# A change to a kernel

A Trainium2 kernel in raw Bass. Each change is traced through the code before it is run; then its result is given, and at the end why.

## The inputs

From the reference program:

~~~python
kernel_name = 'mk_pixart_resid_d1_seqx_r8_f84a0d'
~~~

The reference program's inputs, by name, type and shape:

~~~text
x: float32 [16, 64, 256]
ctx_2048: float32 [16, 64, 256]
itok_B_779_1933: int32 [16]
L0_ffn_ln_w: float32 [256]
L0_ffn_ff_ln_w: float32 [256]
L0_ffn_wq: float32 [256, 2048]
L0_ffn_wk: float32 [256, 512]
L0_ffn_wv: float32 [256, 512]
L0_ffn_wo: float32 [2048, 256]
L0_ffn_gate_w: float32 [256, 8]
L0_ffn_w1: float32 [8, 256, 896]
L0_ffn_w3: float32 [8, 256, 896]
L0_ffn_w2: float32 [8, 896, 256]
~~~

## The kernel

This version passes the check below. Parts that the changes do not touch are left out, as marked.

~~~python
from contextlib import ExitStack
import math
import concourse.bass as bass
from concourse import mybir
F32 = mybir.dt.float32
F32R = mybir.dt.float32r
I32 = mybir.dt.int32
ALU = mybir.AluOpType
ACT = mybir.ActivationFunctionType
AX = mybir.AxisListType
U32 = mybir.dt.uint32
P = 128
B, S, D = 16, 64, 256
NP = B // 2
AH, AD = 8, 8
J, HH = 4, 2
TERMS = 3
KR = 1 + TERMS * AD
H, KVH, HD = 16, 4, 128
KT = D // P
GROUPS = H // KVH + 1
QKV = (H + 2 * KVH) * HD
B_SCALE = 1.0 / math.sqrt(HD)
MASKED = -1e30
LOADS_B = 10 + NP
E, FF = 8, 896
FT = FF // P
FA = 512
TA = FA // P
TOKENS = B * S
N_SLOTS = 2 * TOKENS // P + E - 1
REGION = TOKENS // P
BLOCKS = (E + 1) * REGION
CONSTS = dict(expert=(E,), region_row=(E,), steps=(E, REGION - 1), upto=(E, E), slot=(N_SLOTS,),
              per_expert=(3, E - 1), start=(4, N_SLOTS), store=(2, N_SLOTS))
R_STEPS = 11
EARLY = NP - 2
TABLE_STEPS = 18
ZEROED = 11 + 2 * J
A_SCALE = 1.0 / (math.sqrt(64) * math.log(20))
EPS = 1e-5
def const_table(np):
    odd = np.arange(E - 1) % 2
    t = dict(
        expert=np.arange(E), region_row=np.arange(E) * REGION * P,
        steps=np.broadcast_to(np.arange(1, REGION) * P, (E, REGION - 1)),
        upto=np.tril(np.ones((E, E))), slot=np.arange(N_SLOTS),
        per_expert=np.stack([1 - 2 * odd, 48 * odd, 48 * (1 - odd) * (np.arange(E - 1) > 0)]),
        start=np.stack([np.zeros(N_SLOTS), np.full(N_SLOTS, 48), np.full(N_SLOTS, 48), np.arange(N_SLOTS)]),
        store=16 * np.stack([np.arange(N_SLOTS) % 2 == b for b in range(2)]))
    flat = np.concatenate([t[k].reshape(-1) for k in CONSTS]).astype(np.float32)
    return np.broadcast_to(flat, (P, flat.size))
def const_at(name):
    at = 0
    for key, shape in CONSTS.items():
        n = math.prod(shape)
        if key == name:
            return at, at + n
        at += n
    return 0, at
RING_H, RING_L, RING_P, RING_O, RING_T, RING_USES = 0, 1, 2, 6, 10, 15
def ring_at(t, use):
    return 1 + GROUPS + RING_USES * t + use
def ahead(p, b, k):
    return p + (b + k) // 2, (b + k) % 2
def pixart_layer(nc, x, ctx_in, k_length, ln_w, ff_ln_w, wq, wk, wv, wo, gate_w, w1, w3, w2,
                 ident, upper, rope, causal, consts, out):
    ctx = ExitStack()
    with ctx:
        def sb(name, shape, dt=F32):
            return ctx.enter_context(nc.sbuf_tensor(name, shape, dt))
        def sem(name):
            return ctx.enter_context(nc.semaphore(name))
# ... lines 74 to 76 left out
        qk_dram = nc.dram_tensor("qk_split", [3, B, HH, J, AD, TERMS, D], F32, kind="Internal").ap()
        xg_dram = nc.dram_tensor("expert_rows", [BLOCKS * P, D], F32, kind="Internal").ap()
# ... lines 79 to 110 left out
        seen = sb("seen", [P, E])
# ... lines 112 to 135 left out
        def cview(name, pattern=None, **kw):
            a, b = const_at(name)
            v = cst[:, a:b]
            return v.rearrange(pattern, **kw) if pattern else v
        stage = ctx.enter_context(ExitStack())
        def tmp(name, shape, dt=F32):
            return stage.enter_context(nc.sbuf_tensor(name, shape, dt))
        ctx_all, qn = tmp("ctx_all", [P, NP, D]), tmp("qn", [P, NP, D])
        q_hi, k_hi, k_lo = (tmp(n, [P, NP, D], F32R) for n in ("q_hi", "k_hi", "k_lo"))
        q_lo = qn[:].bitcast(F32R)
        p_t = [tmp(f"p_t{i}", [P, 2, J, HH, D]) for i in range(2)]
# ... lines 147 to 153 left out
        rstd = tmp("rstd", [P, NP])
        v_t = tmp("v_t", [P, 2, B, AH, AD + 1])
        q_b = [tmp(f"q_b{i}", [P, HH, D], F32R) for i in range(2)]
        k_1 = [tmp(f"k_1{i}", [P, HH, J, D], F32R) for i in range(2)]
        k_2 = [tmp(f"k_2{i}", [P, HH, J, D], F32R) for i in range(2)]
        q_m = [tmp(f"q_m{i}", [P, HH, D], F32R) for i in range(2)]
        v_b = [tmp(f"v_b{i}", [P, 2, AH, 32]) for i in range(2)]
        negmax = [tmp(f"negmax{i}", [P, 2, HH, P]) for i in range(2)]
        o_s = tmp("o_s", [P, HH, D])
        rsum = tmp("rsum", [P, HH, 2, J])
# ... lines 164 to 202 left out
        psum = ctx.enter_context(nc.psum_tensor("psum", [P, 8, 512], F32))
# ... lines 204 to 207 left out
        ps_ot = psum[:, 6, 0:D]
        ps_o = psum[:, 7, :].rearrange("p (h q) -> p h q", h=HH)
        ps_proj = [psum[:, i, :] for i in range(2)]
        ps_ring = [psum[:, i, :] for i in (2, 3, 6)]
        ps_sc = psum[:, 4:6, :].rearrange("p b (h k) -> p (b h) k", k=S)
        ps_wo = psum[:, 7, 0:D]
        ps_lg = psum[:, 7, D:D + E]
        ps_pos = psum[:, 7, D + E:D + 2 * E]
        ps_h = [[psum[:, 2 * part + m, :] for m in range(2)] for part in range(2)]
        ps_gt = [psum[:, 4 + part, :] for part in range(2)]
        ps_xt = psum[:, 6, 0:KT * P]
        ps_y = psum[:, 7, 0:D]
        ld_w, filled, cleared, pr_zero = sem("ld_w"), sem("filled"), sem("cleared"), sem("pr_zero")
        bst_ok, var_ok, rstdb_ok, xr_ok, sq_ok, msv_ok, rms_ok = (sem(n) for n in (
            "bst_ok", "var_ok", "rstdb_ok", "xr_ok", "sq_ok", "msv_ok", "rms_ok"))
        hb_ok, ring_ok, ring_free, proj_ok, proj_free = (sem(n) for n in (
            "hb_ok", "ring_ok", "ring_free", "proj_ok", "proj_free"))
        rope_mul, rope_ok, sc_ok, masked_ok, smax_ok, sub_ok, exps_ok, ssum_ok, srec_ok, pr_ok = (sem(n) for n in (
            "rope_mul", "rope_ok", "sc_ok", "masked_ok", "smax_ok", "sub_ok", "exps_ok", "ssum_ok", "srec_ok", "pr_ok"))
        wo_ok, x2_ok, sum_ok, sq2_ok, msv2_ok, rms2_ok, h2_ok = (sem(n) for n in (
            "wo_ok", "x2_ok", "sum_ok", "sq2_ok", "msv2_ok", "rms2_ok", "h2_ok"))
        lg_ok, pos_ok, routed, sent, total_ok, table_ok, e21_ok = (sem(n) for n in (
            "lg_ok", "pos_ok", "routed", "sent", "total_ok", "table_ok", "e21_ok"))
        ld_e = [sem(f"ld_e{i}") for i in range(2)]
        xt_ok, xst_ok, hid_ok, silu_ok, g_ok, gt_ok, gts_ok, y_ok, ys_ok = (sem(n) for n in (
            "xt_ok", "xst_ok", "hid_ok", "silu_ok", "g_ok", "gt_ok", "gts_ok", "y_ok", "ys_ok"))
        ld_xs = [sem(f"ld_xs{i}") for i in range(2)]
        wr_y = [sem(f"wr_y{i}") for i in range(2)]
        got = [sem(f"got{t}") for t in range(NP)]
        ld_wq, whi_ok, wlo_ok, hlo_ok = (sem(n) for n in ("ld_wq", "whi_ok", "wlo_ok", "hlo_ok"))
        wlo_kv, stores_ok = sem("wlo_kv"), sem("stores_ok")
        mix_ok, placed, gates_ok, seen_ok = sem("mix_ok"), sem("placed"), sem("gates_ok"), sem("seen_ok")
        ld_x, ld_ctx, ld_c, ld_k = sem("ld_x"), sem("ld_ctx"), sem("ld_c"), sem("ld_k")
        zeroed = sem("zeroed")
        stats, veps_ok, rstd_ok, qn_ok = sem("stats"), sem("veps_ok"), sem("rstd_ok"), sem("qn_ok")
        qhi_ok, qlo_ok, khi_ok, klo_ok = sem("qhi_ok"), sem("qlo_ok"), sem("khi_ok"), sem("klo_ok")
        klen_ok, klog_ok, s_ok = sem("klen_ok"), sem("klog_ok"), sem("s_ok")
        vt_ps, vt_ok = sem("vt_ps"), sem("vt_ok")
        wr_q, wr_k = ([sem(f"{n}{i}") for i in range(2)] for n in ("wr_q", "wr_k"))
        ld_q = [sem(f"ld_q{i}") for i in range(2)]
        ld_k1 = [sem(f"ld_k1{i}") for i in range(2)]
        ld_k2 = [sem(f"ld_k2{i}") for i in range(2)]
        vb_ok, os_ok, t_ok = sem("vb_ok"), sem("os_ok"), sem("t_ok")
        s1_ok, max_ok, maxt_ok, qm_ok = sem("s1_ok"), sem("max_ok"), sem("maxt_ok"), sem("qm_ok")
        s2_ok, exp_ok, pv_ok, rsum_ok, aout_ok = sem("s2_ok"), sem("exp_ok"), sem("pv_ok"), sem("rsum_ok"), sem("aout_ok")
        ot_ok, x1_ok, wr_out = sem("ot_ok"), sem("x1_ok"), sem("wr_out")
        def write_term(queue, w, t, src, tiles, done):
            for b in range(2):
                dst = qk_dram[w].rearrange("(p b) h j d t c -> b t (h j d) p c", b=2)[b, t]
                queue.dma_start(dst[:, tiles, :], src[b * S:(b + 1) * S, tiles, :].bitcast(F32)).then_inc(done, 16)
        block = ctx.enter_context(nc.Block())
        @block.sync
        def _(sp):
            sp.dma_start(x_all[:], x_rows).then_inc(ld_x, 16)
            sp.dma_start(ctx_all[:], ctx_rows).then_inc(ld_ctx, 16)
            for b in range(2):
                src = k_length.rearrange("(o p b) -> b o p", o=1, b=2)[b].broadcast_to([S, NP])
                with nc.allow_non_contiguous_dma(reason="16 lengths"):
                    sp.dma_start(klen_i[b * S:(b + 1) * S, :], src).then_inc(ld_k, 16)
            sp.dma_start(idn[:], ident).then_inc(ld_c, 16)
            first = slice(0, 2)
            sp.wait_ge(khi_ok, 1)
            write_term(sp, 2, 0, k_hi, first, wr_k[0])
            write_term(sp, 2, 1, k_hi, first, wr_k[0])
            sp.wait_ge(qhi_ok, 1)
            write_term(sp, 1, 0, q_hi, first, wr_q[0])
            write_term(sp, 1, 2, q_hi, first, wr_q[0])
            sp.wait_ge(klo_ok, 1)
            write_term(sp, 2, 2, k_lo, first, wr_k[0])
            sp.wait_ge(qlo_ok, 1)
            write_term(sp, 1, 1, q_lo, first, wr_q[0])
            sp.wait_ge(zeroed, ZEROED)
            sp.wait_ge(wr_k[0], 2 * TERMS * 16)
            sp.wait_ge(wr_q[0], 2 * TERMS * 16)
            def load_q(p, b):
                n = 2 * p + b
                for j in range(J):
                    src = qk_dram[1, bass.ds(n, 1), :, j].rearrange("o h d t c -> (o d t) h c")
                    sp.dma_start(q_b[b][32 * j + 1:32 * j + KR, :, :].bitcast(F32), src).then_inc(ld_q[b], 16)
            def load_k(p, b, dst, done):
                n = 2 * p + b
                for j in range(J):
                    src = qk_dram[2, bass.ds(n, 1), :, j].rearrange("o h d t c -> (o d t) h c")
                    sp.dma_start(dst[b][32 * j + 1:32 * j + KR, :, j, :].bitcast(F32), src).then_inc(done[b], 16)
            for n in range(2):
                load_q(0, n)
                load_k(0, n, k_1, ld_k1)
                load_k(0, n, k_2, ld_k2)
            def load_tile(p):
                for b in range(2):
                    n = 2 * p + b
                    sp.wait_ge(s1_ok, 4 * n + 4)
                    sp.wait_ge(zeroed, ZEROED)
                    load_k(p + 1, b, k_1, ld_k1)
                    sp.wait_ge(qm_ok, n + 1)
                    sp.wait_ge(qhi_ok, 1)
                    load_q(p + 1, b)
                    sp.wait_ge(s2_ok, 8 * (n + 1))
                    sp.wait_ge(qlo_ok, 1)
                    load_k(p + 1, b, k_2, ld_k2)
            load_tile(0)
            sp.wait_ge(wr_k[1], 2 * TERMS * 16)
            sp.wait_ge(wr_q[1], 2 * TERMS * 16)
            with sp.Fori(1, NP - 1) as p:
                load_tile(p)
            sp.wait_ge(cleared, 16 * NP)
            sp.wait_ge(sent, 2 * NP * 16)
            sp.wait_ge(table_ok, TABLE_STEPS)
            def slot_block(s):
                return sp.value_load(tab[0:1, 3, s], min_val=0, max_val=BLOCKS - 1)
            def load_rows(i, b, block):
                sp.dma_start(xs[b][:].rearrange("p (o d) -> p o d", o=1),
                             xg_blocks[:, bass.ds(block, 1), :]).then_inc(ld_xs[b], 16)
            def store_rows(i, b, block):
                sp.wait_ge(ys_ok, 2 * i + b + 1)
                if b == 0:
                    sp.wait_ge(cleared, 16 * NP)
                else:
                    sp.wait_ge(zeroed, ZEROED)
                sp.dma_start(xg_blocks[:, bass.ds(block, 1), :],
                             y_s[b][:].rearrange("p (o d) -> p o d", o=1)).then_inc(wr_y[b], 16)
            for b in range(2):
                load_rows(0, b, slot_block(slice(b, b + 1)))
            with sp.Fori(0, (N_SLOTS - 3) // 2) as i:
                for b in range(2):
                    s = 2 * i + b
                    following = slot_block(bass.ds(s + 2, 1))
                    this = slot_block(bass.ds(s, 1))
                    sp.wait_ge(xt_ok, s + 1)
                    load_rows(i + 1, b, following)
                    store_rows(i, b, this)
            for s in range(N_SLOTS - 3, N_SLOTS):
                if s + 2 < N_SLOTS:
                    following = slot_block(slice(s + 2, s + 3))
                    sp.wait_ge(xt_ok, s + 1)
                    load_rows(s // 2 + 1, s % 2, following)
                store_rows(s // 2, s % 2, slot_block(slice(s, s + 1)))
            for t in range(NP):
                sp.wait_ge(mix_ok, 2 * t + 2)
                sp.dma_start(out_rows[:, t, :], mix[:, t, :]).then_inc(wr_out, 16)
            sp.wait_ge(wr_out, NP * 16)
            for b in range(2):
                sp.wait_ge(wr_y[b], (N_SLOTS + 1 - b) // 2 * 16)
        @block.gpsimd
        def _(pool):
            nc.gpsimd.memset(zeros[:], 0.0).then_inc(filled, 1)
            nc.gpsimd.memset(mhalf[:], -0.5).then_inc(filled, 1)
            nc.gpsimd.memset(ones[:], 1.0).then_inc(filled, 1)
            nc.gpsimd.memset(seen[:], 0.0).then_inc(filled, 1)
            for i in range(2):
                nc.gpsimd.memset(q_b[i][:].bitcast(F32), 0.0).then_inc(zeroed, 1)
                nc.gpsimd.memset(k_1[i][:].bitcast(F32), 0.0).then_inc(zeroed, 1)
            nc.gpsimd.memset(k_2[0][:].bitcast(F32), 0.0).then_inc(zeroed, 1)
            pool.wait_ge(veps_ok, 1)
            pool.wait_ge(filled, 4)
            nc.gpsimd.tensor_tensor(rstd[:], veps[:], mhalf[:], ALU.pow).then_inc(rstd_ok, 1)
            nc.gpsimd.memset(v_t[:], 1.0).then_inc(zeroed, 1)
            nc.gpsimd.memset(k_2[1][:].bitcast(F32), 0.0).then_inc(zeroed, 1)
            for i in range(2):
                nc.gpsimd.memset(negmax[i][:], 0.0).then_inc(zeroed, 1)
                nc.gpsimd.memset(v_b[i][:], 0.0).then_inc(zeroed, 1)
            pool.wait_ge(zeroed, 11)
            for i in range(2):
                for j in range(J):
                    nc.gpsimd.memset(k_2[i][32 * j:32 * j + 1, :, j, :].bitcast(F32), 1.0).then_inc(zeroed, 1)
            pool.wait_ge(zeroed, ZEROED)
            pool.wait_ge(vt_ok, 8)
            def take_values(p, b, first=False):
                n = 2 * p + b
                if not first:
                    pool.wait_ge(pv_ok, n - 1)
                pool.wait_ge(zeroed, ZEROED)
                nc.gpsimd.tensor_copy(v_b[b][:, :, :, 0:AD + 1],
                                      v_t[:, :, bass.ds(n, 1), :, :].rearrange("p a o h d -> p a (o h) d")).then_inc(vb_ok, 1)
            take_values(0, 0, True)
            take_values(0, 1, True)
            pool.wait_ge(filled, 1)
            def load_part(p):
                heads = bass.ds(p * (H // NP) * HD, H // NP * HD)
                pool.dma_start(raw_q, wq.rearrange("(k p) n -> p k n", p=P)[:, :, heads]).then_inc(ld_wq, 16)
                heads = bass.ds(p * (H // NP), H // NP)
                pool.dma_start(wo_s[:, heads, :], wo.rearrange("(h p) n -> p h n", p=P)[:, heads, :]).then_inc(ld_w, 16)
            def clear_part(p):
                pool.dma_start(xg_blocks[:, bass.ds(p * (BLOCKS // NP), BLOCKS // NP), :],
                              zeros[:].rearrange("p (o d) -> p o d", o=1).broadcast_to([P, BLOCKS // NP, D])).then_inc(cleared, 16)
            others = slice(2, NP)
            pool.wait_ge(ld_k2[1], 16 * J)
            for t in range(TERMS):
                write_term(pool, 2, t, (k_hi, k_hi, k_lo)[t], others, wr_k[1])
            for t in range(TERMS):
                write_term(pool, 1, t, (q_hi, q_lo, q_hi)[t], others, wr_q[1])
            for dst, src in (
                    (gw[:], gate_w.rearrange("(k p) n -> p k n", p=P)),
                    (ffw[:], ff_ln_w.rearrange("(o d) -> o d", o=1).broadcast_to([P, D])),
                    (cos_sin[:], rope), (mask[:], causal), (upp[:], upper), (cst[:], consts)):
                pool.dma_start(dst, src).then_inc(ld_w, 16)
            with nc.allow_non_contiguous_dma(reason="256 weights, one per partition and tile"):
                for k in range(KT):
                    pool.dma_start(lnw[:, k:k + 1], ln_w.rearrange("(k p o) -> k p o", p=P, o=1)[k]).then_inc(ld_w, 16)
            pool.wait_ge(wr_k[1], 2 * TERMS * 16)
            pool.wait_ge(wr_q[1], 2 * TERMS * 16)
            for i, w in enumerate((wk, wv)):
                pool.dma_start(raw_kv[:, :, 512 * i:512 * i + 512], w.rearrange("(k p) n -> p k n", p=P)).then_inc(ld_w, 16)
            def part_of(w, p):
                return w[:, :, bass.ds(p * (H // NP) * HD, H // NP * HD)]
            def rest_of_part(p):
                pool.wait_ge(whi_ok, p + 1)
                pool.wait_ge(filled, 4)
                nc.gpsimd.tensor_tensor(part_of(wqkv_lo, p), raw_q, part_of(wqkv_hi, p).bitcast(F32),
                                        ALU.subtract).then_inc(wlo_ok, 1)
            def next_part(p):
                rest_of_part(p - 1)
                pool.wait_ge(wlo_ok, p)
                load_part(p)
# ... lines 422 to 430 left out
            def layernorm_roots(tiles, group):
                pool.wait_ge(var_ok, group)
                nc.gpsimd.tensor_tensor(rstd_b[:, tiles], var_b[:, tiles], mhalf[:, tiles], ALU.pow).then_inc(rstdb_ok, 1)
            def rms_roots(tiles, group):
                pool.wait_ge(msv_ok, group)
                nc.gpsimd.tensor_tensor(rms_b[:, tiles], msv_b[:, tiles], mhalf[:, tiles], ALU.pow).then_inc(rms_ok, 1)
            layernorm_roots(slice(0, EARLY), 1)
            next_part(NP - 2)
            take_values(NP - 1, 1)
            clear_part(NP - 1)
            next_part(NP - 1)
            rms_roots(slice(0, EARLY), 1)
            rest_of_part(NP - 1)
            for p in range(2):
                clear_part(p)
            pool.wait_ge(ot_ok, NP)
            nc.gpsimd.memset(pr[:], 0.0).then_inc(pr_zero, 1)
            layernorm_roots(slice(EARLY, NP), 2)
            def load_expert(e):
                i = e % 2
                for m, w in enumerate((w1, w3)):
                    pool.dma_start(w13[:, i, :, m, :], w[e].rearrange("(k p) f -> p k f", p=P)).then_inc(ld_e[i], 16)
                pool.dma_start(w2_s[:, i, :, :], w2[e].rearrange("(f p) d -> p f d", p=P)).then_inc(ld_e[i], 16)
            def add_rope(t, c):
                pool.wait_ge(rope_mul, 3 * (GROUPS * t + c + 1))
                heads = slice(4 * c, 4 * c + 4)
                nc.gpsimd.tensor_tensor(rc[:, heads, :], rc[:, heads, :], rs[:, c % 2], ALU.add).then_inc(rope_ok, 1)
            def send(t):
                pool.wait_ge(cleared, 16 * NP)
                pool.wait_ge(routed, R_STEPS * (t + 1))
                nc.gpsimd.tensor_tensor(seen[:], seen[:], chosen[:], ALU.add).then_inc(seen_ok, 1)
                for i in range(2):
                    nc.gpsimd.indirect_dma_start(
                        xg_dram, bass.IndirectOffsetOnAxis(dest[:, i:i + 1], 0), h2_b[:], None).then_inc(sent, 16)
            def inverse_root(t):
                pool.wait_ge(msv2_ok, t + 1)
                nc.gpsimd.tensor_tensor(rms2[:], msv2[:], mhalf[:, 0:1], ALU.pow).then_inc(rms2_ok, 1)
            def step(t):
                fixed = isinstance(t, int)
                if not fixed or t > 0:
                    inverse_root(t - 1)
                if not fixed or t < NP - 1:
                    for c in range(GROUPS):
                        add_rope(t + 1, c)
                if not fixed or t > 0:
                    send(t - 1)
            for c in range(GROUPS):
                add_rope(0, c)
            rms_roots(slice(EARLY, NP), 2)
            step(0)
            load_expert(0)
# ... lines 482 to 486 left out
            send(NP - 1)
            pool.wait_ge(table_ok, TABLE_STEPS)
            for e in range(2, E):
                done = pool.value_load(ends_i[0:1, e - 2:e - 1], min_val=1, max_val=N_SLOTS)
                pool.wait_ge(y_ok, done)
                nc.gpsimd.tensor_tensor(freed[:, e:e + 1], ones[:, 0:1], ones[:, 0:1], ALU.mult)
                load_expert(e)
            pool.wait_ge(stores_ok, 4)
            for b in range(2):
                done = pool.value_load(stores[0:1, b:b + 1], min_val=16, max_val=(N_SLOTS + 1) // 2 * 16)
                pool.wait_ge(wr_y[b], done)
                nc.gpsimd.tensor_tensor(freed[:, b:b + 1], ones[:, 0:1], ones[:, 0:1], ALU.mult)
            for t in range(NP):
                for i in range(2):
                    nc.gpsimd.indirect_dma_start(
                        yg[:, i, t, :], None, xg_dram, bass.IndirectOffsetOnAxis(dest_all[:, t, i:i + 1], 0)).then_inc(got[t], 16)
        @block.scalar
        def _(act):
# ... lines 505 to 508 left out
            act.wait_ge(qn_ok, NP)
            nc.scalar.activation(q_hi[:], qn[:], ACT.Copy).then_inc(qhi_ok, 1)
            for g in range(4):
                act.wait_ge(vt_ps, g + 1)
                act.wait_ge(zeroed, ZEROED)
                for half in range(2):
                    nc.scalar.copy(
                        v_t[:, half, 4 * g:4 * g + 4, :, 0:AD].rearrange("p b h d -> p (b h) d"),
                        psum[:, g, 256 * half:256 * half + 256].rearrange("p (n d) -> p n d", d=AD)).then_inc(vt_ok, 1)
            def exps(p, b, first):
                n = 2 * p + b
                if not first:
                    act.wait_ge(pv_ok, n - 1)
                for u in range(8):
                    khalf, j = u // 4, u % 4
                    act.wait_ge(s2_ok, 8 * n + u + 1)
                    nc.scalar.activation(
                        p_t[b][:, khalf, j, :, :],
                        ps_s2[u % 2].rearrange("p (h q) -> p h q", h=HH), ACT.Exp).then_inc(exp_ok, 1)
            def take_out(p, b):
                n = 2 * p + b
                act.wait_ge(pv_ok, n + 1)
                if not isinstance(n, int) or n > 0:
                    act.wait_ge(t_ok, n)
                nc.scalar.copy(o_s[:], ps_o).then_inc(os_ok, 1)
            exps(0, 0, True)
            exps(0, 1, True)
            def part_of(w, p):
                return w[:, :, bass.ds(p * (H // NP) * HD, H // NP * HD)]
            def round_part(p):
                act.wait_ge(ld_wq, 16 * (p + 1))
                act.wait_ge(filled, 4)
                nc.scalar.activation(part_of(wqkv_hi, p), raw_q, ACT.Copy).then_inc(whi_ok, 1)
            act.wait_ge(wr_k[1], 2 * TERMS * 16)
            act.wait_ge(wr_q[1], 2 * TERMS * 16)
            with act.Fori(1, NP) as p:
                for b in range(2):
# ... lines 546 to 548 left out
            def squares(tiles):
                for t in tiles:
                    act.wait_ge(xr_ok, t + 1)
                    if t:
                        act.wait_ge(sq_ok, t)
                    nc.scalar.activation(sq[:], xr_all[:, t, :], ACT.Square, accum_out=ms_b[:, t:t + 1]).then_inc(sq_ok, 1)
# ... lines 555 to 559 left out
            def take_h(t, at, last_inc=1):
                act.wait_ge(ring_ok, at + 1)
                for k in range(KT):
                    i = nc.scalar.activation(h_hi[:, k, :], ps_ring[0][:, P * k:P * k + P], ACT.Copy,
                                             scale=lnw[:, k:k + 1])
                i.then_inc(ring_free, last_inc)
            def take_proj(t, c):
                act.wait_ge(proj_ok, (GROUPS + 1) * t + c + 1)
                nc.scalar.copy(raw[:, 4 * c:4 * c + 4, :].rearrange("p h d -> p (h d)"),
                               ps_proj[c % 2]).then_inc(proj_free, 1)
            def take_v(t):
                act.wait_ge(proj_ok, (GROUPS + 1) * (t + 1))
                nc.scalar.copy(v_s[:], ps_proj[GROUPS % 2]).then_inc(proj_free, 1)
            def take_heads(dst, i, at, bank):
                act.wait_ge(ring_ok, at + 1)
                nc.scalar.copy(dst[:, 4 * i:4 * i + 4, :].rearrange("p h n -> p (h n)"),
                               ps_ring[bank]).then_inc(ring_free, 1)
            def take_h2(at, bank, inc=1):
                act.wait_ge(ring_ok, at + inc)
                nc.scalar.copy(h2_t[:].rearrange("p k n -> p (k n)"), ps_ring[bank][:, 0:D]).then_inc(ring_free, inc)
            def step(t):
# ... lines 581 to 586 left out
                for half in range(2):
                    if not last:
                        take_proj(t + 1, half)
                    heads = slice(half * H // 2, (half + 1) * H // 2)
                    act.wait_ge(sub_ok, 2 * t + half + 1)
                    nc.scalar.activation(sc[:, heads, :], sc[:, heads, :], ACT.Exp).then_inc(exps_ok, 1)
# ... lines 593 to 607 left out
            def square(t):
                act.wait_ge(x2_ok, t + 1)
                nc.scalar.activation(sq[:], x2[:], ACT.Square, accum_out=ms2[:]).then_inc(sq2_ok, 1)
# ... lines 611 to 623 left out
            take_h2(ring_at(NP - 1, RING_T), RING_T % 3)
            act.wait_ge(table_ok, 1)
            nc.scalar.activation(e21[:], d21[:], ACT.Exp).then_inc(e21_ok, 1)
            def take_xt(s):
                act.wait_ge(xt_ok, s + 1)
                nc.scalar.copy(xs_t[:].rearrange("p k n -> p (k n)"), ps_xt).then_inc(xst_ok, 1)
            def silu(s, part):
                cols = slice(0, FA) if part == 0 else slice(FA, FF)
                act.wait_ge(hid_ok, 4 * s + 2 * part + 1)
                nc.scalar.activation(sil[:, cols], ps_h[part][0][:, 0:cols.stop - cols.start], ACT.Silu).then_inc(silu_ok, 1)
            def take_gt(s, part):
                tiles = slice(0, TA) if part == 0 else slice(TA, FT)
                act.wait_ge(gt_ok, 2 * s + part + 1)
                nc.scalar.copy(g_t[:, tiles, :].rearrange("p f n -> p (f n)"),
                               ps_gt[part][:, 0:P * (tiles.stop - tiles.start)]).then_inc(gts_ok, 1)
            def slot(s, last=False):
                silu(s, 1)
                take_gt(s, 0)
                if not last:
                    take_xt(s + 1)
                take_gt(s, 1)
                if not last:
                    silu(s + 1, 0)
            take_xt(0)
            silu(0, 0)
            with act.Fori(0, N_SLOTS - 1) as s:
                slot(s)
            slot(N_SLOTS - 1, last=True)
        @block.vector
        def _(dve):
            dve.wait_ge(ld_x, 16)
            for p in range(NP):
                nc.vector.bn_stats(st[:, p, :], x_all[:, p, :]).then_inc(stats, 1)
            dve.wait_ge(stats, NP)
            for p in range(NP):
                nc.vector.bn_aggr(mv[:, p, :], st[:, p, :]).then_inc(stats, 1)
            dve.wait_ge(stats, 2 * NP)
            nc.vector.tensor_scalar(veps[:], mv[:, :, 1], EPS, None, ALU.add).then_inc(veps_ok, 1)
            dve.wait_ge(ld_k, 32)
            nc.vector.tensor_copy(klen[:], klen_i[:]).then_inc(klen_ok, 1)
            dve.wait_ge(rstd_ok, 1)
            dve.wait_ge(klog_ok, 1)
            nc.vector.scalar_tensor_tensor(out=rstd_s[:], in0=klog[:], scalar=A_SCALE, in1=rstd[:],
                                           op0=ALU.mult, op1=ALU.mult).then_inc(s_ok, 1)
            dve.wait_ge(s_ok, 1)
            for p in range(NP):
                nc.vector.tensor_scalar(qn[:, p, :], x_all[:, p, :], mv[:, p, 0:1], rstd_s[:, p:p + 1],
                                        ALU.subtract, ALU.mult).then_inc(qn_ok, 1)
            dve.wait_ge(khi_ok, 1)
            dve.wait_ge(ld_ctx, 16)
            nc.vector.tensor_tensor(k_lo[:], ctx_all[:], k_hi[:].bitcast(F32), ALU.subtract).then_inc(klo_ok, 1)
            dve.wait_ge(qhi_ok, 1)
            dve.wait_ge(qn_ok, NP)
            nc.vector.tensor_tensor(q_lo, qn[:], q_hi[:].bitcast(F32), ALU.subtract).then_inc(qlo_ok, 1)
            def maxima(p, b, c, first):
                n = 2 * p + b
                if c == 0 and not first:
                    dve.wait_ge(maxt_ok, n - 1)
                dve.wait_ge(s1_ok, 4 * n + c + 1)
                nc.vector.tensor_reduce(negmax[b][:, c // 2, :, 64 * (c % 2):64 * (c % 2) + 64:32], ps_s1[c % 2], AX.X, ALU.max,
                                        negate=True).then_inc(max_ok, 1)
            def with_max(p, b):
                n = 2 * p + b
                dve.wait_ge(maxt_ok, n + 1)
                dve.wait_ge(ld_q[b], 16 * J * (p + 1))
                nc.vector.tensor_tensor(q_m[b][:], q_b[b][:].bitcast(F32),
                                        ps_max.rearrange("p (h q) -> p h q", h=HH), ALU.add).then_inc(qm_ok, 1)
# ... lines 691 to 702 left out
            def add_x(p):
                dve.wait_ge(ot_ok, p + 1)
                nc.vector.tensor_tensor(x_all[:, bass.ds(p, 1), :].rearrange("p o d -> p (o d)"),
                                        x_all[:, bass.ds(p, 1), :].rearrange("p o d -> p (o d)"),
                                        ps_ot, ALU.add).then_inc(x1_ok, 1)
            def step(p, b):
# ... lines 709 to 717 left out
                if b == 1 and (not fixed or n >= 3):
                    add_x(p - 1)
            dve.wait_ge(zeroed, ZEROED)
            for c in range(4):
                maxima(0, 0, c, True)
# ... lines 723 to 727 left out
            def row_stats(tiles):
                done = 2 * tiles.start
                dve.wait_ge(x1_ok, tiles.stop)
                for t in tiles:
                    nc.vector.bn_stats(st_b[:, t, :], x_all[:, t, :]).then_inc(bst_ok, 1)
                dve.wait_ge(bst_ok, done + len(tiles))
                for t in tiles:
                    nc.vector.bn_aggr(mv_b[:, t, :], st_b[:, t, :]).then_inc(bst_ok, 1)
                dve.wait_ge(bst_ok, done + 2 * len(tiles))
                cols = slice(tiles.start, tiles.stop)
                nc.vector.tensor_scalar(var_b[:, cols], mv_b[:, cols, 1], EPS, None, ALU.add).then_inc(var_ok, 1)
            def centre(tiles, group):
                dve.wait_ge(rstdb_ok, group)
                for t in tiles:
                    nc.vector.tensor_scalar(xr_all[:, t, :], x_all[:, t, :], mv_b[:, t, 0:1], rstd_b[:, t:t + 1],
                                            ALU.subtract, ALU.mult).then_inc(xr_ok, 1)
            def mean_squares(tiles):
                dve.wait_ge(sq_ok, tiles.stop)
                cols = slice(tiles.start, tiles.stop)
                nc.vector.tensor_scalar(msv_b[:, cols], ms_b[:, cols], 1.0 / D, EPS, ALU.mult, ALU.add).then_inc(msv_ok, 1)
            row_stats(range(EARLY))
# ... lines 749 to 756 left out
            def rows(a, t):
                return a[:, bass.ds(t, 1), :].rearrange("p o d -> p (o d)")
            def norm_rows(t):
                if not isinstance(t, int) or t > 0:
                    dve.wait_ge(proj_ok, (GROUPS + 1) * (t - 1) + 1)
                    dve.wait_ge(zeroed, ZEROED)
                nc.vector.tensor_tensor(h_b[:], rows(xr_all, t), rms_b[:, bass.ds(t, 1)].broadcast_to([P, D]),
                                        ALU.mult).then_inc(hb_ok, 1)
            def rest_of_rows(t, at):
                dve.wait_ge(ring_free, at + 1)
                for k in range(KT):
                    nc.vector.scalar_tensor_tensor(
                        out=h_lo[:, k, :], in0=ps_ring[0][:, P * k:P * k + P], scalar=lnw[:, k:k + 1],
                        in1=h_hi[:, k, :].bitcast(F32), op0=ALU.mult, op1=ALU.subtract).then_inc(hlo_ok, 1)
            def rope_products(t, c):
                dve.wait_ge(proj_free, (GROUPS + 1) * t + c + 1)
                if c >= 2:
                    dve.wait_ge(rope_ok, GROUPS * t + c - 1)
                heads = slice(4 * c, 4 * c + 4)
                tables = cos_sin[:].rearrange("p (t o) d -> p t o d", o=1)
                nc.vector.tensor_tensor(rc[:, heads, :], raw[:, heads, :],
# ... lines 778 to 782 left out
            def per_head(a, half):
                return a[:, half * H // 2:(half + 1) * H // 2]
# ... lines 785 to 798 left out
            def probabilities(t, half):
# ... lines 800 to 805 left out
                for b in range(2):
                    rws = slice(b * S, (b + 1) * S)
                    nc.vector.tensor_tensor(
                        per_head(pr, half)[rws, :, b, :], per_head(sc, half)[rws],
                        per_head(srec, half)[rws].rearrange("p (h o) -> p h o", o=1).broadcast_to([S, H // 2, S]),
                        ALU.mult).then_inc(pr_ok, 1)
            def choose(t):
                def after(i):
                    dve.wait_ge(routed, R_STEPS * t + i)
# ... lines 815 to 821 left out
                nc.vector.tensor_copy(ixf[:], ix[:, 0:2]).then_inc(routed, 1)
                dve.wait_ge(zeroed, ZEROED)
                nc.vector.tensor_copy(rows(top_all, t), top2[:]).then_inc(placed, 1)
                after(5)
# ... lines 826 to 832 left out
            def place(t):
                def after(i):
                    dve.wait_ge(routed, R_STEPS * t + i)
# ... lines 836 to 845 left out
                nc.vector.tensor_copy(dest[:], dest_f[:]).then_inc(routed, 1)
                dve.wait_ge(zeroed, ZEROED)
                nc.vector.tensor_copy(rows(dest_all, t), dest_f[:]).then_inc(placed, 1)
            def add_residual(t):
                dve.wait_ge(wo_ok, t + 1)
                dve.wait_ge(zeroed, ZEROED)
                nc.vector.tensor_tensor(x2[:], ps_wo, rows(xr_all, t), ALU.add).then_inc(x2_ok, 1)
                dve.wait_ge(x2_ok, t + 1)
                dve.wait_ge(zeroed, ZEROED)
                nc.vector.tensor_tensor(rows(x_all, t), rows(x_all, t), x2[:], ALU.add).then_inc(sum_ok, 1)
            def second_variance(t):
                dve.wait_ge(sq2_ok, t + 1)
                nc.vector.tensor_scalar(msv2[:], ms2[:], 1.0 / D, EPS, ALU.mult, ALU.add).then_inc(msv2_ok, 1)
            def second_norm(t):
                if not isinstance(t, int) or t > 0:
                    dve.wait_ge(sent, 32 * t)
                dve.wait_ge(rms2_ok, t + 1)
                nc.vector.scalar_tensor_tensor(out=h2_b[:], in0=x2[:], scalar=rms2[:, 0:1], in1=ffw[:],
                                               op0=ALU.mult, op1=ALU.mult).then_inc(h2_ok, 1)
# ... lines 865 to 894 left out
            nc.vector.tensor_tensor(wqkv_lo[:, :, H * HD:], raw_kv, wqkv_hi[:, :, H * HD:].bitcast(F32),
                                    ALU.subtract).then_inc(wlo_kv, 1)
            norm_rows(1)
            row_stats(range(EARLY, NP))
# ... lines 899 to 918 left out
            def after(i):
                dve.wait_ge(table_ok, i)
            dve.wait_ge(routed, R_STEPS * NP)
            nc.vector.tensor_tensor(d21[:], top_all[:, :, 1], top_all[:, :, 0], ALU.subtract).then_inc(table_ok, 1)
            dve.wait_ge(total_ok, 1)
            nc.vector.tensor_copy(tot[:], ps_pos).then_inc(table_ok, 1)
            after(2)
            nc.vector.tensor_tensor(over[:], tot[:].rearrange("p (e o) -> p e o", o=1).broadcast_to([P, E, REGION - 1]),
                                    cview("steps", "p (e j) -> p e j", e=E), ALU.is_gt).then_inc(table_ok, 1)
            after(3)
            nc.vector.tensor_reduce(n_tiles[:], over[:], AX.X, ALU.add).then_inc(table_ok, 1)
            after(4)
            nc.vector.tensor_scalar(n_tiles[:], n_tiles[:], 1.0, None, ALU.add).then_inc(table_ok, 1)
            nc.vector.tensor_copy(weigh[:, 0:3, :], cview("per_expert", "p (r e) -> p r e", r=3)).then_inc(table_ok, 1)
            after(5)
            nc.vector.tensor_tensor(upto_s[:], n_tiles[:].rearrange("p (o e) -> p o e", o=1).broadcast_to([P, E, E]),
                                    cview("upto", "p (a e) -> p a e", a=E), ALU.mult).then_inc(table_ok, 1)
            nc.vector.tensor_scalar(weigh[:, 3, :], n_tiles[:, 0:E - 1], -1.0, float(REGION),
                                    ALU.mult, ALU.add).then_inc(table_ok, 1)
            after(7)
            nc.vector.tensor_reduce(ends[:], upto_s[:], AX.X, ALU.add).then_inc(table_ok, 1)
            after(9)
            nc.vector.tensor_copy(ends_i[:], ends[:]).then_inc(table_ok, 1)
            nc.vector.tensor_tensor(
                past[:], cview("slot", "p (s o) -> p s o", o=1).broadcast_to([P, N_SLOTS, E - 1]),
                ends[:, 0:E - 1].rearrange("p (o e) -> p o e", o=1).broadcast_to([P, N_SLOTS, E - 1]),
                ALU.is_ge).then_inc(table_ok, 1)
            after(11)
            for r in range(4):
                nc.vector.tensor_tensor(pastw[:, r], past[:], weigh[:, r:r + 1, :].broadcast_to([P, N_SLOTS, E - 1]),
                                        ALU.mult).then_inc(table_ok, 1)
            after(15)
            nc.vector.tensor_reduce(tab_f[:], pastw[:], AX.X, ALU.add).then_inc(table_ok, 1)
            after(16)
            nc.vector.tensor_tensor(tab_f[:], tab_f[:], cview("start", "p (r s) -> p r s", r=4), ALU.add).then_inc(table_ok, 1)
            after(17)
            nc.vector.tensor_copy(tab[:], tab_f[:]).then_inc(table_ok, 1)
            nc.vector.tensor_tensor(
                used[:], ends[:, E - 1:E].rearrange("p (o e) -> p o e", o=1).broadcast_to([P, 2, N_SLOTS]),
                cview("slot", "p (o s) -> p o s", o=1).broadcast_to([P, 2, N_SLOTS]), ALU.is_gt).then_inc(stores_ok, 1)
            dve.wait_ge(stores_ok, 1)
            nc.vector.tensor_tensor(used[:], used[:], cview("store", "p (b s) -> p b s", b=2), ALU.mult).then_inc(stores_ok, 1)
            dve.wait_ge(stores_ok, 2)
            nc.vector.tensor_reduce(stores_f[:], used[:], AX.X, ALU.add).then_inc(stores_ok, 1)
            dve.wait_ge(stores_ok, 3)
            nc.vector.tensor_copy(stores[:], stores_f[:]).then_inc(stores_ok, 1)
            dve.wait_ge(e21_ok, 1)
            nc.vector.tensor_scalar(den[:], e21[:], 1.0, None, ALU.add).then_inc(gates_ok, 1)
# ... lines 967 to 970 left out
            def products(s, part):
                cols = slice(0, FA) if part == 0 else slice(FA, FF)
                dve.wait_ge(silu_ok, 2 * s + part + 1)
                dve.wait_ge(hid_ok, 4 * s + 2 * part + 2)
                nc.vector.tensor_tensor(g_s[:, cols], sil[:, cols], ps_h[part][1][:, 0:cols.stop - cols.start],
                                        ALU.mult).then_inc(g_ok, 1)
            def take_y(i, b):
                dve.wait_ge(y_ok, 2 * i + b + 1)
                if not isinstance(i, int) or i > 0:
                    dve.wait_ge(wr_y[b], 16 * i)
                nc.vector.tensor_copy(y_s[b][:], ps_y).then_inc(ys_ok, 1)
            def slot(i, b):
                products(2 * i + b, 1)
                if not isinstance(i, int) or 2 * i + b + 1 < N_SLOTS:
                    products(2 * i + b + 1, 0)
                take_y(i, b)
# ... lines 987 to 1003 left out
        def _(pe):
# ... lines 1005 to 1075 left out
            def back_rows(p):
                pe.wait_ge(aout_ok, 4 * p + 4)
                for a in range(2):
                    i = nc.tensor.transpose(ps_ot[:, 128 * a:128 * a + 128],
                                            a_out[:, a].rearrange("p b h j d -> p (b h j d)"), idn[:])
                i.then_inc(ot_ok, 1)
# ... lines 1082 to 1098 left out
            pe.wait_ge(vt_ok, 8)
            pe.wait_ge(zeroed, ZEROED)
            for c in range(4):
                scores_q(0, 0, c, first=True)
# ... lines 1103 to 1109 left out
            def use_ring(at):
                if not isinstance(at, int) or at >= 3:
                    pe.wait_ge(ring_free, at - 2)
            def rows_t(t, at, inc=1):
                pe.wait_ge(hb_ok, t + 1)
                use_ring(at)
                for k in range(KT):
                    i = nc.tensor.transpose(ps_ring[0][:, P * k:P * k + P], h_b[:, P * k:P * k + P], idn[:])
                i.then_inc(ring_ok, inc)
            def project(t, c):
# ... lines 1120 to 1122 left out
                if not isinstance(n, int) or n >= 2:
                    pe.wait_ge(proj_free, n - 1)
                cols = slice(512 * c, 512 * c + 512)
                terms = [(h, w[:, k, cols], k) for k in range(KT)
                         for h, w in ((h_hi, wqkv_hi), (h_hi, wqkv_lo), (h_lo, wqkv_hi))]
# ... lines 1128 to 1130 left out
            def heads_t(t, c, at, bank):
                pe.wait_ge(rope_ok, GROUPS * t + c + 1)
                use_ring(at)
                for j in range(4):
                    i = nc.tensor.transpose(ps_ring[bank][:, P * j:P * j + P], rc[:, 4 * c + j, :], idn[:])
                i.then_inc(ring_ok, 1)
            def scores(t):
                pe.wait_ge(ring_free, ring_at(t, 0))
                for h in range(H):
                    for b in range(2):
                        cols = slice(b * S, (b + 1) * S)
                        i = nc.tensor.matmul(ps_sc[cols, h, :], qk_t[:, h, cols], qk_t[:, H + h // (H // KVH), cols],
                                             start=True, stop=True)
                    if h % (H // 2) == H // 2 - 1:
                        i.then_inc(sc_ok, 1)
            def h2_rows(t, at, bank, inc=1):
                pe.wait_ge(h2_ok, t + 1)
                use_ring(at)
                for k in range(KT):
                    i = nc.tensor.transpose(ps_ring[bank][:, P * k:P * k + P], h2_b[:, P * k:P * k + P], idn[:])
                i.then_inc(ring_ok, inc)
            def logits(at):
                pe.wait_ge(ring_free, at + 1)
                for k in range(KT):
                    i = nc.tensor.matmul(ps_lg, h2_t[:, k, :], gw[:, k, :], start=k == 0, stop=k == KT - 1)
                i.then_inc(lg_ok, 1)
            def positions(t):
                pe.wait_ge(routed, R_STEPS * t + 7)
                nc.tensor.matmul(ps_pos, upp[:], chosen[:], start=True, stop=False)
                if not isinstance(t, int) or t > 0:
                    pe.wait_ge(seen_ok, t)
                nc.tensor.matmul(ps_pos, ones[:], seen[:], start=False, stop=True).then_inc(pos_ok, 1)
# ... lines 1163 to 1177 left out
            def project_out(t):
                pe.wait_ge(ring_free, ring_at(t, RING_O + 4))
                if not isinstance(t, int) or t > 0:
                    pe.wait_ge(routed, R_STEPS * t)
                for h in range(H):
                    i = nc.tensor.matmul(ps_wo, o_t[:, h, :], wo_s[:, h, :], start=h == 0, stop=h == H - 1)
                i.then_inc(wo_ok, 1)
# ... lines 1185 to 1212 left out
            for c in range(GROUPS + 1):
                if c == 4:
                    pe.wait_ge(wlo_kv, 1)
                project(0, c)
            for c in range(GROUPS):
# ... lines 1218 to 1227 left out
            def slot_value(r, s, least, most):
                return pe.value_load(tab[0:1, r, s], min_val=least, max_val=most)
            def x_t(i, b):
                pe.wait_ge(ld_xs[b], 16 * (i + 1))
                for k in range(KT):
                    m = nc.tensor.transpose(ps_xt[:, P * k:P * k + P], xs[b][:, P * k:P * k + P], idn[:])
                m.then_inc(xt_ok, 1)
            def hidden(s, part, buf, ms=(0, 1)):
                n = FA if part == 0 else FF - FA
                for m in ms:
                    for k in range(KT):
                        i = nc.tensor.matmul(ps_h[part][m][:, 0:n], xs_t[:, k, :],
                                             w13[:, bass.ds(buf, 1), k, m, FA * part:FA * part + n].rearrange("p o f -> p (o f)"),
                                             start=k == 0, stop=k == KT - 1)
                    i.then_inc(hid_ok, 1)
            def slot_values(at):
                return [slot_value(0, at, 0, 1)] + [slot_value(1 + i, at, 48, 48 * E // 2) for i in range(2)]
            def hidden_a(s, buf, due):
                for i in range(2):
                    pe.wait_ge(ld_e[i], due[i])
                pe.wait_ge(xst_ok, s + 1)
                hidden(s, 0, buf)
            def g_transposed(s, part):
                pe.wait_ge(g_ok, 2 * s + part + 1)
                tiles = range(0, TA) if part == 0 else range(TA, FT)
                for f in tiles:
                    at = P * (f - tiles[0])
                    i = nc.tensor.transpose(ps_gt[part][:, at:at + P], g_s[:, P * f:P * f + P], idn[:])
                i.then_inc(gt_ok, 1)
            def outputs(s, part, buf, first=False):
                pe.wait_ge(gts_ok, 2 * s + part + 1)
                if part == 0 and not first:
                    pe.wait_ge(ys_ok, s)
                pe.wait_ge(zeroed, ZEROED)
                for f in (range(0, TA) if part == 0 else range(TA, FT)):
                    i = nc.tensor.matmul(ps_y, g_t[:, f, :],
                                         w2_s[:, bass.ds(buf, 1), f, :].rearrange("p o d -> p (o d)"),
                                         start=f == 0, stop=f == FT - 1)
                if part == 1:
                    i.then_inc(y_ok, 1)
            def slot(i, b):
                s = 2 * i + b
                fixed = isinstance(s, int)
                last = fixed and s == N_SLOTS - 1
                at, following = (slice(s, s + 1), slice(s + 1, s + 2)) if fixed else (bass.ds(s, 1), bass.ds(s + 1, 1))
                buf = slot_value(0, at, 0, 1)
                if not last:
                    next_buf, *due = slot_values(following)
                hidden(s, 1, buf, (0,))
                g_transposed(s, 0)
                hidden(s, 1, buf, (1,))
                if not last:
                    x_t(*ahead(i, b, 1))
                outputs(s, 0, buf, fixed and s == 0)
                g_transposed(s, 1)
                if not last:
                    hidden_a(s + 1, next_buf, due)
                outputs(s, 1, buf)
            pe.wait_ge(table_ok, TABLE_STEPS)
            x_t(0, 0)
            buf, *due = slot_values(slice(0, 1))
            hidden_a(0, buf, due)
            slot(0, 0)
            slot(0, 1)
            with pe.Fori(1, N_SLOTS // 2) as i:
                for b in range(2):
                    slot(i, b)
            slot(N_SLOTS // 2, 0)
def kernel(**inputs):
    import numpy as np
    import concourse.bacc as bacc
    from concourse.bass_utils import run_bass_kernel_spmd
    nc = bacc.Bacc("TRN2", target_bir_lowering=False, num_devices=1)
    arrays = {}
    def given(name, a):
        a = np.ascontiguousarray(a)
        arrays[f"in_{name}"] = a
        return nc.dram_tensor(f"in_{name}", a.shape, mybir.dt.from_np(a.dtype), kind="ExternalInput").ap()
    out = nc.dram_tensor("out_0", (B, S, D), F32, kind="ExternalOutput").ap()
    angle = np.arange(S, dtype=np.float32)[:, None] * (
        np.float32(1000000.0) ** (-np.arange(0, HD, 2, dtype=np.float32) / np.float32(HD)))[None, :]
    cos, sin = np.cos(angle), np.sin(angle)
    rope = np.stack([np.stack([cos, cos], -1).reshape(S, HD), np.stack([-sin, sin], -1).reshape(S, HD)], 1)
    rope = np.concatenate([rope, rope], 0).astype(np.float32)
    causal = np.where(np.arange(S)[:, None] >= np.arange(S)[None, :], 0.0, MASKED).astype(np.float32)
    weights = [given(k, inputs["L0_ffn_" + k]) for k in
               ("ln_w", "ff_ln_w", "wq", "wk", "wv", "wo", "gate_w", "w1", "w3", "w2")]
    pixart_layer(nc, given("x", inputs["x"]), given("ctx", inputs["ctx_2048"]),
                 given("k_length", inputs["itok_B_779_1933"]), *weights,
                 given("ident", np.eye(P, dtype=np.float32)),
                 given("upper", np.triu(np.ones((P, P), np.float32), 1)),
                 given("rope", rope), given("causal", np.concatenate([causal, causal], 0)),
# ... lines 1320 to 1323 left out
~~~

## The check

Each version is built for the chip and then run in the instruction-level simulator with its race detector on. The run must end, and the outputs must be finite and agree with the reference within bounds. A version can fail by a data race, a semaphore race, a deadlock, NaN or inf, wrong values, a read of memory that it has not written, or a refusal by the build. The simulator fills memory that was never written with NaN and refuses most reads of bytes that still belong to an earlier tile.

## Change 1, to the kernel above

~~~diff
--- before.py
+++ after.py
@@ -271,9 +271,6 @@
             write_term(sp, 2, 1, k_hi, first, wr_k[0])
             sp.wait_ge(qhi_ok, 1)
             write_term(sp, 1, 0, q_hi, first, wr_q[0])
-            write_term(sp, 1, 2, q_hi, first, wr_q[0])
-            sp.wait_ge(klo_ok, 1)
-            write_term(sp, 2, 2, k_lo, first, wr_k[0])
             sp.wait_ge(qlo_ok, 1)
             write_term(sp, 1, 1, q_lo, first, wr_q[0])
             sp.wait_ge(zeroed, ZEROED)
@@ -312,7 +309,6 @@
                 load_tile(p)
             sp.wait_ge(cleared, 16 * NP)
             sp.wait_ge(sent, 2 * NP * 16)
-            sp.wait_ge(table_ok, TABLE_STEPS)
             def slot_block(s):
                 return sp.value_load(tab[0:1, 3, s], min_val=0, max_val=BLOCKS - 1)
             def load_rows(i, b, block):
@@ -326,8 +322,9 @@
                     sp.wait_ge(zeroed, ZEROED)
                 sp.dma_start(xg_blocks[:, bass.ds(block, 1), :],
                              y_s[b][:].rearrange("p (o d) -> p o d", o=1)).then_inc(wr_y[b], 16)
-            for b in range(2):
-                load_rows(0, b, slot_block(slice(b, b + 1)))
+            load_rows(0, 0, 0)
+            sp.wait_ge(table_ok, TABLE_STEPS)
+            load_rows(0, 1, slot_block(slice(1, 2)))
             with sp.Fori(0, (N_SLOTS - 3) // 2) as i:
                 for b in range(2):
                     s = 2 * i + b
@@ -356,20 +353,20 @@
             nc.gpsimd.memset(seen[:], 0.0).then_inc(filled, 1)
             for i in range(2):
                 nc.gpsimd.memset(q_b[i][:].bitcast(F32), 0.0).then_inc(zeroed, 1)
-                nc.gpsimd.memset(k_1[i][:].bitcast(F32), 0.0).then_inc(zeroed, 1)
-            nc.gpsimd.memset(k_2[0][:].bitcast(F32), 0.0).then_inc(zeroed, 1)
+                nc.gpsimd.memset(negmax[i][:], 0.0).then_inc(zeroed, 1)
+                nc.gpsimd.memset(v_b[i][:], 0.0).then_inc(zeroed, 1)
+            nc.gpsimd.memset(v_t[:], 1.0).then_inc(zeroed, 1)
             pool.wait_ge(veps_ok, 1)
             pool.wait_ge(filled, 4)
             nc.gpsimd.tensor_tensor(rstd[:], veps[:], mhalf[:], ALU.pow).then_inc(rstd_ok, 1)
-            nc.gpsimd.memset(v_t[:], 1.0).then_inc(zeroed, 1)
-            nc.gpsimd.memset(k_2[1][:].bitcast(F32), 0.0).then_inc(zeroed, 1)
-            for i in range(2):
-                nc.gpsimd.memset(negmax[i][:], 0.0).then_inc(zeroed, 1)
-                nc.gpsimd.memset(v_b[i][:], 0.0).then_inc(zeroed, 1)
             pool.wait_ge(zeroed, 11)
             for i in range(2):
                 for j in range(J):
                     nc.gpsimd.memset(k_2[i][32 * j:32 * j + 1, :, j, :].bitcast(F32), 1.0).then_inc(zeroed, 1)
+            pool.wait_ge(klo_ok, 1)
+            write_term(pool, 2, 2, k_lo, slice(0, 2), wr_k[0])
+            pool.wait_ge(qhi_ok, 1)
+            write_term(pool, 1, 2, q_hi, slice(0, 2), wr_q[0])
             pool.wait_ge(zeroed, ZEROED)
             pool.wait_ge(vt_ok, 8)
             def take_values(p, b, first=False):
@@ -651,6 +648,9 @@
             slot(N_SLOTS - 1, last=True)
         @block.vector
         def _(dve):
+            for i in range(2):
+                nc.vector.memset(k_1[i][:].bitcast(F32), 0.0).then_inc(zeroed, 1)
+                nc.vector.memset(k_2[i][:].bitcast(F32), 0.0).then_inc(zeroed, 1)
             dve.wait_ge(ld_x, 16)
             for p in range(NP):
                 nc.vector.bn_stats(st[:, p, :], x_all[:, p, :]).then_inc(stats, 1)
@@ -1283,10 +1283,9 @@
                 if not last:
                     hidden_a(s + 1, next_buf, due)
                 outputs(s, 1, buf)
+            x_t(0, 0)
+            hidden_a(0, 0, (48, 48))
             pe.wait_ge(table_ok, TABLE_STEPS)
-            x_t(0, 0)
-            buf, *due = slot_values(slice(0, 1))
-            hidden_a(0, buf, due)
             slot(0, 0)
             slot(0, 1)
             with pe.Fori(1, N_SLOTS // 2) as i:
~~~

### Trace

1. The diff, hunk by hunk.
- Hunk 1 (SP): removes `write_term(sp, 1, 2, q_hi, ...)`, the `klo_ok` wait and `write_term(sp, 2, 2, k_lo, ...)`; touches `qk_dram`, `wr_q[0]`, `wr_k[0]`.
- Hunk 2 (SP): removes `sp.wait_ge(table_ok, TABLE_STEPS)` after the `sent` wait.
- Hunk 3 (SP): the first `load_rows` uses constant block 0 ahead of the `table_ok` wait; touches `xs[0]`, `xg_blocks`, `ld_xs[0]`, `tab`.
- Hunk 4 (Pool): memsets reordered, `k_1`/`k_2` zeroing removed, the two terms now written from Pool on `wr_k[0]`, `wr_q[0]`; touches `zeroed`, `negmax`, `v_b`, `v_t`.
- Hunk 5 (DVE): four memsets of `k_1[i]`, `k_2[i]` that increment `zeroed`.
- Hunk 6 (PE): `x_t(0, 0)` and `hidden_a(0, 0, (48, 48))` move ahead of the `table_ok` wait; PSUM banks 6, 0, 1; `ld_e`, `xst_ok`, `hid_ok`.

2. The count on `zeroed`. Before: Pool gave 4 + 1 + 2 + 4 = 11, then 2·J = 8 ones, total 19 = `ZEROED`. After: Pool gives 3·2 + 1 = 7, DVE gives 4, total 11, then 8 more, total 19. The constants still agree.

3. Can different increments meet `pool.wait_ge(zeroed, 11)`? The eight `memset(k_2[i][32 * j:32 * j + 1, :, j, :], 1.0)` come after that wait on Pool, so before it passes only 7 + 4 = 11 increments exist and all are needed. The DVE zeroing of `k_2` is therefore complete before the ones are written. Every other printed wait is at 19, the full total. SP's `load_k` into `k_1`, `k_2` follows `sp.wait_ge(zeroed, ZEROED)`, which covers the DVE memsets. The operand is SBUF viewed as F32, legal for VectorE, and the next DVE instruction, `bn_stats`, touches `st` and `x_all` only.

4. Cycles at the start. Pool waits `veps_ok`, which DVE gives after its memsets and the statistics without needing Pool. `klo_ok` needs `khi_ok`, `ld_ctx` and the `qn` chain, which needs `rstd_ok`; Pool gives that before its new waits. `qhi_ok` needs `qn_ok` at 8. ACT's wait on `zeroed` at 19 comes after `qhi_ok`, and Pool's ones are issued before `pool.wait_ge(klo_ok, 1)`. No wait depends on a later one.

5. Sources and totals of the moved terms. `k_lo` is read after `klo_ok`, `q_hi` after `qhi_ok`. Each `write_term` issues 2 DMAs of 16. `wr_k[0]`: SP terms 0, 1 give 64, Pool term 2 gives 32, total 96 = `2 * TERMS * 16`. `wr_q[0]`: SP terms 0, 1 give 64, Pool term 2 gives 32, total 96. The waits at 96 take the full count. The destinations differ by `t`, so no bytes overlap. Both sides are F32, so no cast arises. SP's lost `klo_ok` wait guarded only the removed DMA, and `wr_k[0]` at 96 implies it.

6. Which kinds of queue increment these semaphores? Before the change every printed DMA semaphore has one issuer: `ld_x`, `ld_ctx`, `ld_k`, `ld_c`, `wr_k[0]`, `wr_q[0]`, `ld_q`, `ld_k1`, `ld_k2`, `ld_xs`, `wr_y`, `wr_out` on SP; `wr_k[1]`, `wr_q[1]`, `ld_w`, `ld_wq`, `ld_e`, `cleared`, `sent`, `got` on Pool. The pair `wr_k[0]`/`wr_k[1]` is split by issuer. After the change `wr_k[0]` and `wr_q[0]` are incremented by SP's hardware-generated DMAs and by Pool's software-generated ones. The Trainium skill, page "DMA: Bandwidth & Descriptors", tells kernel authors to dedicate a semaphore to a DMA use and requires it to be 0 at the first DMA use.

7. Running that rule against the new order. SP issues its two `k_hi` terms after `khi_ok` at 1. Pool issues its term after `rstd`, the wait at 11, eight memsets and `klo_ok`, which DVE gives only after `khi_ok` and after eight `qn` instructions. Nothing makes Pool's first DMA on `wr_k[0]` precede SP's increments, and nothing orders SP's completions with Pool's issue either: `wr_k[0]` holds anything from 0 to 64 when Pool first uses it, most likely already 64. For `wr_q[0]`, both queues are released by `qhi_ok`, so SP's 32 for term 0 are in flight as Pool starts. If the rule is read per semaphore, SP's first use sees 0 and it holds. If it is read per queue, Pool's first use breaks it, through increments unordered with Pool's use. The Trainium skill does not say which reading the check enforces, so this suspicion stays open.

8. Slot 0's constants. `tab[r, s]` is `start` plus the sum over `past * weigh`. `past[0, e]` is `0 >= ends[e]`; `n_tiles` is a count plus 1.0, so `ends[e] >= 1` and `past[0, e]` is 0. With `start` column 0 equal to (0, 48, 48, 0), slot 0 has buffer 0, dues (48, 48), block 0. The constants in hunks 3 and 6 match, and 48 is 3 DMAs × 16 per `load_expert`.

9. SP's early `load_rows(0, 0, 0)`. It reads `xg_blocks` block 0 after `cleared` at 128 and `sent` at 256 = 8 tiles × 2 × 16, the full counts. It writes `xs[0]`, whose allocation is left out. `sent` at 256 follows `routed` at 88 through `send(7)`, so the routing chain is complete. The first read of `tab` on SP still follows `table_ok` at 18.

10. PE's early `x_t(0, 0)` writes bank 6, shared with `ps_ring[2]` and `ps_ot`. It waits `ld_xs[0]` at 16, which follows `sent` at 256 and `routed` at 88. The last `take_h2` uses `RING_T % 3` = 1, bank 3. The `RING_O` uses 6 to 9 fall on ring banks 0, 1, 2, 0 if the same modulo holds, and `project_out` waits `ring_free` past them before `wo_ok`, which leads to `routed`. Bank 6 is free by that chain. ACT's `take_xt(0)` follows only `table_ok` at 1 and reads bank 6, while DVE's `tensor_copy(tot[:], ps_pos)` reads bank 7 and `hidden(0, 0, 0)` writes banks 0 and 1: four different banks. `hidden_a` waits `xst_ok` at 1 and `ld_e` at 48 twice. `load_expert(1)` and PE's increment of `total_ok` are in left-out lines. PE's first `slot_value` still follows `table_ok` at 18.

11. Neighbours during the table steps. ACT's `take_xt(0)` and `silu(0, 0)` can now write `xs_t` and `sil` while DVE builds the table. Their allocations are left out, so an overlap with table buffers is not shown. DVE's `products` reads bank 1 after `hid_ok` at 2, as printed.

12. Weighing. The counts, the constants for slot 0 and the PSUM banks close. The one open place is the new sharing of `wr_k[0]` and `wr_q[0]` between SP's and Pool's queues, met in the first microseconds and on every schedule, against the rule to dedicate a DMA semaphore that is 0 at first use. If that is enforced, the likeliest form is a semaphore race at `write_term(pool, 2, 2, k_lo, slice(0, 2), wr_k[0])`, with a refusal at build as the second form. If it is not enforced, the version should pass; the riskiest other access is the bank 6 write in `x_t(0, 0)`, closed by `pe.wait_ge(ld_xs[b], 16 * (i + 1))`. The forecast is a semaphore race, held with moderate confidence.

Verdict before the run: it fails with a semaphore race (chance of passing: 42 in 100).

### Result

The version failed with a data race.

~~~text
RaceCondition: Serialization hazard (Pool instruction with Q7 core 2 writing SBUF partitions 32-47 then Pool instruction with Q7 core 0 writing SBUF partitions 32-47): the earlier instruction is Pool instruction #17 and engine Pool is only synchronized with Pool instructions through #15 when the current instruction issues; two Q7 cores both reading, or both writing, the same 16 SBUF partitions at the same time can corrupt data and hang the Pool engine (seen on trn2 hardware). Make the Pool engine wait for the earlier instruction's completion before it issues the current one.
Earlier instruction:
I-482 :  PL TensorTensor wait:S[filled]>=4 out=[dt.float32@rstd_set:[[8, 128], [1, 8]]] in=[dt.float32@veps_set:[[8, 128], [1, 8]], dt.float32@mhalf_set:[[8, 128], [1, 8]]] op=AluOpType.pow  update:S[rstd_ok]++1
Current instruction:
I-485 :  PL Memset out=[dt.float32@k_20_set+65792:[[2048, 1], [1024, 2], [1, 256]]] mode=Const constant=1065353216  update:S[zeroed]++1
~~~

## Trying a fix

I-482 is the Pool `tensor_tensor` that writes `rstd` on 128 partitions, so its Q7 core 2 writes 32-47. I-485 starts at 65792 = 32·2048 + 256, the `k_2[0]` ones with j = 1. Cores count from the operand's start partition, so core 0 serves partition 32. Nothing between them waits for I-482, Pool instruction #17; Pool is synchronized only through #15. `pool.wait_ge(zeroed, 11)` counts seven Pool memsets, all issued before `rstd`, and four from DVE. Before the change, six memsets that increment `zeroed` followed `rstd` and belonged to the 11, so the wait also put `rstd` behind it. Hunk 4's reordering lost that. Pool must wait for `rstd_ok` before the ones; that covers all eight and leaves the moved memsets alone. No other printed Pool compute instruction starts above partition 0.

~~~diff
--- before.py
+++ after.py
@@ -360,4 +360,5 @@
             pool.wait_ge(filled, 4)
             nc.gpsimd.tensor_tensor(rstd[:], veps[:], mhalf[:], ALU.pow).then_inc(rstd_ok, 1)
+            pool.wait_ge(rstd_ok, 1)
             pool.wait_ge(zeroed, 11)
             for i in range(2):
~~~

`rstd_ok` reaches 1 when the power completes, so no core still writes `rstd` when the first ones memset issues. Pool gives that increment itself, ahead of the wait, so no cycle arises and no count changes. The full `zeroed` count of 19 still implies a finished `rstd`. A second fault may remain hidden in the semaphores shared by SP and Pool, `wr_k[0]` and `wr_q[0]`, or in overlaps among left-out allocations; their waits take full totals, so passing is likelier. Chance of passing: 77 in 100.

The patched version stopped with an error in the simulator.

~~~text
RuntimeError: Attempt to update semaphore #193 wr_k0 in software dma but it must start at 0 and instead its value is 64
~~~

### A second try, on top of the first

The first fault is gone: the run passed the ones memsets and shows one that it hid, suspected in steps 6 and 7. The message names `wr_k0`, number 193, and the value 64 at a software DMA that must find 0. SP's terms 0 and 1 on `wr_k[0]` are 2 · 2 · 16 = 64, landed when Pool reaches its term, which waits on `klo_ok`. Hunk 4 set it off by moving that term to Pool with SP's semaphore. Step 6's rule is enforced: the software-generated DMAs need their own semaphore. `wr_q[0]` has the same slip, with SP's terms 0 and 1 also giving 64. One new semaphore, `wr_p`, can carry Pool's four DMAs, total 64. Reusing `wr_k[1]` and `wr_q[1]` would shift totals awaited elsewhere.

~~~diff
--- before.py
+++ after.py
@@ -245,4 +245,5 @@
         vt_ps, vt_ok = sem("vt_ps"), sem("vt_ok")
         wr_q, wr_k = ([sem(f"{n}{i}") for i in range(2)] for n in ("wr_q", "wr_k"))
+        wr_p = sem("wr_p")
         ld_q = [sem(f"ld_q{i}") for i in range(2)]
         ld_k1 = [sem(f"ld_k1{i}") for i in range(2)]
@@ -275,6 +276,7 @@
             write_term(sp, 1, 1, q_lo, first, wr_q[0])
             sp.wait_ge(zeroed, ZEROED)
-            sp.wait_ge(wr_k[0], 2 * TERMS * 16)
-            sp.wait_ge(wr_q[0], 2 * TERMS * 16)
+            sp.wait_ge(wr_k[0], 2 * 2 * 16)
+            sp.wait_ge(wr_q[0], 2 * 2 * 16)
+            sp.wait_ge(wr_p, 2 * 2 * 16)
             def load_q(p, b):
                 n = 2 * p + b
@@ -366,7 +368,7 @@
                     nc.gpsimd.memset(k_2[i][32 * j:32 * j + 1, :, j, :].bitcast(F32), 1.0).then_inc(zeroed, 1)
             pool.wait_ge(klo_ok, 1)
-            write_term(pool, 2, 2, k_lo, slice(0, 2), wr_k[0])
+            write_term(pool, 2, 2, k_lo, slice(0, 2), wr_p)
             pool.wait_ge(qhi_ok, 1)
-            write_term(pool, 1, 2, q_hi, slice(0, 2), wr_q[0])
+            write_term(pool, 1, 2, q_hi, slice(0, 2), wr_p)
             pool.wait_ge(zeroed, ZEROED)
             pool.wait_ge(vt_ok, 8)
~~~

Pool's first DMA on `wr_p` finds 0, and only Pool increments it. SP waits for 64 on each of three semaphores, the full totals, so all six terms have landed before `load_q` and `load_k` read them. Pool issues both terms before it waits on anything that SP's loads release, so no cycle arises. One more semaphore likely fits. A left-out wait at 96 on `wr_k[0]` or `wr_q[0]` would hang, but is unlikely; passing is expected. Chance of passing: 82 in 100.

The patched version passed the check.

The last run confirms that both reported faults are gone and that the totals of 64 are reached; the patched version was not run on a chip. The patch cures both and keeps every move of the change. It gives up Pool's overlap of the `rstd` power with the ones memsets. Moving `memset(v_t[:], 1.0)` back behind the power would also mend the first. "likely fits" and the left-out waits at 96 were guesses. Hunks 3 and 6 were never run alone.

## Why change 1 failed

Two Q7 cores must not both write, or both read, the same 16 partitions at the same time, even in different tensors: the first message states the rule and shows it on `rstd` and `k_2[0]`. The Trainium skill's "GPSIMD Engine Reference" says consecutive Pool instructions are no barrier between cores. The message reports corruption and hangs seen on trn2.

The second fault breaks the rule named in step 6 as it applies to Pool's software-generated DMAs: the semaphore of such a DMA is dedicated to them and is 0 at their first use. The simulator applies it to a software-generated DMA even where hardware-generated ones have already raised the count. One issuer per semaphore protected these terms before.

The trace in hindsight. Step 3 stood on the right line and asked too little: "before it passes only 7 + 4 = 11 increments exist and all are needed." The count is right, but it was tested only against the DVE zeroing of `k_2`. The step checked DVE's neighbours and not Pool's, and never asked whether the wait still covered all earlier Pool work.

Steps 6 and 7 found a real second fault: the second run stopped at the shared `wr_k[0]` with the 64 that step 7 called most likely. Step 12 was still false to call it the "one open place", since Pool reaches the ones memsets before its first `write_term`. Its forecast of a semaphore race fits neither result: the first was a data race, the second a simulator error about a start value. Its "If it is not enforced, the version should pass" was false too, because the power and the memset collide whichever semaphores the terms use.

Step 10 is false where it says that `take_xt(0)` "follows only `table_ok` at 1": `take_xt(0)` also waits for `xt_ok` at 1. The patched version gives Pool's terms `wr_p`, so each of these DMA semaphores has one issuer again. The totals 19, 96, 128, 256, 88 and 48 agree with the constants for the version traced; some of the increments behind 128, 256 and 88, and the call `load_expert(1)`, are in left-out lines.

To carry over. When Pool instructions that increment a counted semaphore are moved or handed to another engine, list which earlier Pool instructions the wait still covers. Check in particular, counting the cores from each operand's start partition, that where two Pool instructions put different Q7 cores on the same 16 partitions, both reading or both writing, a wait or an explicit drain between them covers the completion of the earlier one. When a DMA moves from SP to Pool, give it a semaphore that only Pool's DMAs raise and that is 0 at their first use, and split the awaited totals.
